# A change to a kernel

A Trainium2 kernel in Tile for eight cores. Each change is traced through the code before it is run; then its result is given, and at the end why.

## The inputs

From the reference program:

~~~python
kernel_name = 'mk_conv_seq_d2_conv_nchw128_r2_b4e403'
~~~

The reference program's inputs, by name, type and shape, before any split over the cores:

~~~text
x: bfloat16 [16, 64, 64, 64]
L0_conv_w1: bfloat16 [64, 64, 3, 3]
L0_conv_b1: bfloat16 [64]
L0_conv_w2: bfloat16 [64, 64, 3, 3]
L0_conv_b2: bfloat16 [64]
L1_conv_qkv_w: bfloat16 [192, 64]
L1_conv_o1_w: bfloat16 [64, 64]
L1_conv_o2_w: bfloat16 [64, 64]
L1_conv_kln_w: bfloat16 [8, 1, 8]
L1_conv_kln_b: bfloat16 [8, 1, 8]
L1_conv_vln_w: bfloat16 [8, 1, 8]
L1_conv_vln_b: bfloat16 [8, 1, 8]
~~~

## The kernel

This version passes the check below.

~~~python
import numpy as np
from concourse import mybir, bass
from concourse.masks import make_identity
from concourse.libnrt import PhysicalAddress, get_dma_mask_from_physical, logical_to_physical_core_id
ACTF = mybir.ActivationFunctionType
ALU = mybir.AluOpType
AX = mybir.AxisListType
BF = mybir.dt.bfloat16
F32 = mybir.dt.float32
ENG = mybir.EngineType
def input_shard_spec():
    return {"x": (("core_a", "core_b", "hbm"), None, None, None)}
def kernel(tc, ins, outs):
    nc = tc.nc
    out = outs[0]
    x = ins["x"]
    N = 4096
    idx = np.arange(128)
    eye = np.eye(128, dtype=np.float32)
    same = (idx[:, None] // 8 == idx[None, :] // 8).astype(np.float32)
    hm = (idx[:, None] % 64 // 8 == np.arange(8)[None, :]).astype(np.float32)
    gones = (idx[:, None] // 8 == np.arange(16)[None, :]).astype(np.float32)
    half = (idx[:, None] // 64 == idx[None, :] // 64).astype(np.float32)
    mats = nc.inline_tensor(np.concatenate([eye - same / 8.0, gones, half], axis=1).astype(np.float32))
    msk = nc.inline_tensor(np.concatenate([same[:, :64] / N, same[:, :64], hm], axis=1).astype(np.float32))
    with (
        tc.sbuf_pool(name="sb", bufs=1) as sb,
        tc.sbuf_pool(name="wk", bufs=2) as wk,
        tc.psum_pool(name="pp", bufs=1) as pp,
    ):
        zz = sb.tile([128, 512], BF, name="zz")
        nc.vector.memset(zz[:], 0.0)
        xs = [sb.tile([128, 34, 64], BF, name=f"xs{i}") for i in range(2)]
        nc.gpsimd.dma_start(out=xs[0][64:128, 0:18, :], in_=x[0][:, 31:49, :])
        ident = sb.tile([128, 128], BF, name="ident")
        make_identity(nc, ident[:])
        ident = ident[:]
        wn = sb.tile([128, 576], BF, name="wn")
        nc.sync.dma_start(out=wn[0:64, :], in_=ins["L0_conv_w1"].rearrange("o i a b -> o (i a b)"))
        nc.scalar.dma_start(out=wn[64:128, :], in_=ins["L0_conv_w2"].rearrange("o i a b -> o (i a b)"))
        nc.sync.dma_start(out=xs[0][0:64, 1:18, :], in_=x[0][:, 0:17, :])
        nc.sync.dma_start(out=xs[0][0:64, 18:34, :], in_=x[0][:, 17:33, :])
        nc.scalar.dma_start(out=xs[0][64:128, 18:33, :], in_=x[0][:, 49:64, :])
        nc.sync.dma_start(out=xs[1][0:64, 1:34, :], in_=x[1][:, 0:33, :])
        nc.sync.dma_start(out=xs[1][64:128, 0:33, :], in_=x[1][:, 31:64, :])
        warm = sb.tile([128, 1], F32, name="warm")
        nc.scalar.activation(warm[:], zz[:, 0:1], ACTF.Sqrt)
        bias_h = sb.tile([128, 2], BF, name="bias_h")
        for h in range(2):
            for j in range(2):
                nc.gpsimd.dma_start(out=bias_h[64 * h:64 * h + 64, j:j + 1], in_=ins[f"L0_conv_b{j + 1}"].rearrange("(a b) -> a b", b=1))
        mat = sb.tile([128, 272], BF, name="mat")
        nc.gpsimd.dma_start(out=mat[:], in_=mats[:])
        mk = sb.tile([128, 136], F32, name="mk")
        nc.gpsimd.dma_start(out=mk[:], in_=msk[:])
        qkvw = ins["L1_conv_qkv_w"].rearrange("(h t d) i -> t h d i", t=3, d=8)
        wvk = sb.tile([128, 2, 64], BF, name="wvk")
        lm = sb.tile([128, 2, 64], BF, name="lm")
        on2 = sb.tile([64, 2, 64], BF, name="on2")
        nc.gpsimd.dma_start(out=wvk[0:64, 0, :], in_=qkvw[2])
        nc.gpsimd.dma_start(out=wvk[64:128, 0, :], in_=qkvw[1])
        nc.gpsimd.dma_start(out=lm[0:64, 0, :], in_=ins["L1_conv_o1_w"][:, :])
        nc.gpsimd.dma_start(out=lm[64:128, 0, :], in_=qkvw[0])
        nc.gpsimd.dma_start(out=on2[:, 0, :], in_=ins["L1_conv_o2_w"][:, :])
        kb = sb.tile([64, 2, 64], BF, name="kb")
        for j, n in enumerate(("L1_conv_kln_w", "L1_conv_kln_b")):
            src = ins[n].rearrange("h a d -> a (h d)").broadcast_to((64, 64))
            nc.gpsimd.dma_start(out=kb[:, j, :], in_=src)
        colh = sb.tile([128, 2], BF, name="colh")
        for j, s in enumerate(("w", "b")):
            nc.gpsimd.dma_start(out=colh[0:64, j:j + 1], in_=ins[f"L1_conv_vln_{s}"].rearrange("h a d -> (h d) a"))
            nc.gpsimd.dma_start(out=colh[64:128, j:j + 1], in_=ins[f"L1_conv_kln_{s}"].rearrange("h a d -> (h d) a"))
        XT = [sb.tile([128, 34, 66], BF, name=f"XT{i}") for i in range(2)]
        T = [sb.tile([128, 66, 34], BF, name=f"T{i}") for i in range(2)]
        XF = [sb.tile([128, 32, 64], BF, name=f"XF{i}") for i in range(2)]
        OA = [sb.tile([128, 32, 64], BF, name=f"OA{i}") for i in range(2)]
        stage = [sb.tile([128, 8, 2048], BF, name=f"stage{i}") for i in range(2)]
        for i in range(2):
            nc.vector.memset(xs[i][0:64, 0:1, :], 0.0)
            nc.vector.memset(xs[i][64:128, 33:34, :], 0.0)
            for j in (0, 65):
                nc.vector.memset(XT[i][:, :, j:j + 1], 0.0)
                nc.vector.memset(T[i][:, j:j + 1, :], 0.0)
            nc.vector.memset(T[i][0:64, :, 0:1], 0.0)
            nc.vector.memset(T[i][64:128, :, 33:34], 0.0)
        MT = [sb.tile([128, 128], BF, name=f"MT{i}") for i in range(2)]
        o2bd = sb.tile([128, 128], BF, name="o2bd")
        nc.gpsimd.memset(o2bd[:], 0.0)
        rh = [sb.tile([128, 64], BF, name=f"rh{i}") for i in range(2)]
        centre_t = mat[:, 0:128]
        gones_t = mat[:, 128:144]
        half_t = mat[:, 144:272]
        W1 = sb.tile([128, 9, 64], BF, name="W1")
        W2 = sb.tile([128, 9, 64], BF, name="W2")
        bias = sb.tile([128, 2], F32, name="bias")
        nc.vector.tensor_copy(bias[:, 0:1], bias_h[:, 0:1])
        nc.vector.tensor_scalar(bias[:, 1:2], bias_h[:, 1:2], 1.0 / 3.0, None, op0=ALU.mult)
        def one(tag, shape, dt=F32):
            return pp.tile([128, *shape], dt, name=f"p{tag}", tag=f"p{tag}")
        def pair(n, shape):
            return [one(f"{n}{h}", shape) for h in "ab"]
        def small(n, shape, dt=F32):
            return one(f"s{n}", shape, dt)
        def spin(t, n):
            for _ in range(n):
                nc.tensor.matmul(t[:], zz[:, 0:128], zz[:], start=True, stop=True)
        def weights():
            pz = one("2a", [512])
            spin(pz, 6)
            for n, a, b in ((0, 0, 5), (1, 5, 9)):
                pw = small(n, [8, 128], BF)
                for t in range(a, b):
                    for c in range(2):
                        nc.tensor.transpose(pw[64 * c:64 * c + 64, t - a, :], wn[:, t:t + 568:9], ident)
                nc.scalar.copy(W1[:, a:b, :], pw[:, 0:b - a, 0:64])
                nc.vector.tensor_scalar(W2[:, a:b, :], pw[:, 0:b - a, 64:128], 1.0 / 3.0, None, op0=ALU.mult)
            nc.vector.tensor_copy(XT[1][:, :, 1:65], xs[1][:])
            for t in (wvk, lm, on2):
                nc.gpsimd.tensor_copy(t[:, 1, :], t[:, 0, :])
        nc.vector.tensor_copy(XT[0][:, 0:18, 1:65], xs[0][:, 0:18, :])
        nc.vector.tensor_copy(XT[0][:, 18:34, 1:65], xs[0][:, 18:34, :])
        b1 = bias[:, 0:1]
        b2 = bias[:, 1:2]
        TAPS = (3, 4, 5, 6, 7, 8, 0, 1, 2)
        def conv1(i, row, rows, n, mid=None):
            ps = pair(n, [16, 32])
            for k, t in enumerate(TAPS):
                if mid and k == 6:
                    mid()
                dy, dx = divmod(t, 3)
                for r in range(2):
                    for c in range(2):
                        nc.tensor.matmul(
                            ps[r][64 * c:64 * c + 64, 0:rows, :],
                            W1[64 * r:64 * r + 64, t, :],
                            XT[i][64 * r:64 * r + 64, row + dy:row + dy + rows, 32 * c + dx:32 * c + dx + 32],
                            start=(k == 0), stop=(k == 8),
                        )
            return lambda: conv1_out(i, row, rows, ps)
        def conv1_out(i, row, rows, ps):
            for r in range(2):
                lo = 32 * r + row + 1
                for o, s, cs, ci, co in (
                    (0, 0, 128, slice(0, 32), slice(1, 33)),
                    (0, 64, 64, slice(0, 1), slice(33, 34)),
                    (64, 0, 64, slice(31, 32), slice(0, 1)),
                ):
                    dst = T[i][o:o + cs, lo:lo + rows, co]
                    src = ps[r][s:s + cs, 0:rows, ci]
                    if r == 0:
                        nc.scalar.activation(dst, src, ACTF.Relu, bias=b1[s:s + cs], scale=1.0)
                    else:
                        nc.vector.tensor_scalar(dst, src, b1[s:s + cs], 0.0, op0=ALU.add, op1=ALU.max)
        def conv2_mm(i, n, row, rows, res, mid=None):
            ps = pair(n, [16, 32])
            if res:
                for r in range(2):
                    for c in range(2):
                        nc.tensor.matmul(ps[r][64 * c:64 * c + 64, 0:rows, :], ident[:, 64 * c:64 * c + 64], XT[i][:, row + 1:row + 1 + rows, 32 * r + 1:32 * r + 33], start=True, stop=False)
            for k, t in enumerate(TAPS):
                dy, dx = divmod(t, 3)
                if mid and k in mid:
                    mid[k]()
                for r in range(2):
                    for c in range(2):
                        lo = 32 * c + row + dy
                        nc.tensor.matmul(
                            ps[r][64 * c:64 * c + 64, 0:rows, :],
                            W2[64 * r:64 * r + 64, t, :],
                            T[i][64 * r:64 * r + 64, lo:lo + rows, dx:dx + 32],
                            start=(k == 0 and not res), stop=(k == 8),
                        )
            return ps
        def conv2(i, row, rows, n):
            conv2_out(i, row, rows, conv2_mm(i, n, row, rows, False))
        def conv2_out(i, row, rows, ps, res=False):
            lo = row + 1
            for r in range(2):
                xv = XT[i][:, lo:lo + rows, 32 * r + 1:32 * r + 33]
                if res:
                    nc.scalar.activation(xv, ps[r][:, 0:rows, :], ACTF.Identity, bias=b2, scale=1.0)
                    continue
                nc.vector.scalar_tensor_tensor(out=xv, in0=ps[r][:, 0:rows, :], scalar=b2, in1=xv, op0=ALU.add, op1=ALU.add)
            if row == 0:
                nc.vector.tensor_copy(XT[i][0:64, 33, 1:65], XT[i][64:128, 1, 1:65])
            if row + rows == 32:
                nc.vector.tensor_copy(XT[i][64:128, 0, 1:65], XT[i][0:64, 32, 1:65])
        def conv_last(i, n, row, rows, res=False):
            conv_last_out(i, row, rows, conv2_mm(i, n, row, rows, res), res)
        def conv_last_out(i, row, rows, ps, res=False):
            for r in range(2):
                dst = XF[i][:, row:row + rows, 32 * r:32 * r + 32]
                src = ps[r][:, 0:rows, :]
                if not res:
                    xv = XT[i][:, row + 1:row + 1 + rows, 32 * r + 1:32 * r + 33]
                    nc.vector.scalar_tensor_tensor(out=xv, in0=src, scalar=b2, in1=xv, op0=ALU.add, op1=ALU.add)
                    nc.vector.tensor_scalar(dst, xv, 0.0, None, op0=ALU.max)
                elif r == 0 or res == 2:
                    nc.scalar.activation(dst, src, ACTF.Relu, bias=b2, scale=1.0)
                else:
                    nc.vector.tensor_scalar(dst, src, b2, 0.0, op0=ALU.add, op1=ALU.max)
        def piece(i, conv, row, rows, n):
            if conv == 5:
                conv_last(i, n, row, rows)
            elif conv % 2 == 0:
                conv1(i, row, rows, n)()
            else:
                conv2(i, row, rows, n)
        def conv_round(i, rnd, n):
            conv, k = divmod(rnd, 2)
            piece(i, conv, 16 * k, 16, n)
        WVK = sb.tile([128, 128], BF, name="WVK")
        O1T = sb.tile([128, 64], BF, name="O1T")
        WQT = sb.tile([128, 64], BF, name="WQT")
        QB = sb.tile([128, 64], BF, name="QB")
        KD = sb.tile([128, 64], BF, name="KD")
        GT = sb.tile([128, 64], BF, name="GT")
        XQ = sb.tile([128, 2048], BF, name="XQ")
        Q = sb.tile([128, 64], F32, name="Q")
        WW = sb.tile([64, 64], F32, name="WW")
        BK = sb.tile([64, 64], BF, name="BK")
        rhc = sb.tile([128, 64], BF, name="rhc")
        col = sb.tile([128, 3], F32, name="col")
        bvm = sb.tile([64, 64], BF, name="bvm")
        def l1_setup(part):
            if part == 0:
                p = small(0, [128])
                nc.tensor.matmul(p[:], wvk[:].rearrange("p a b -> p (a b)"), centre_t, start=True, stop=True)
                nc.scalar.copy(WVK[:], p[:])
                p = small(1, [64])
                nc.tensor.matmul(p[:], on2[:].rearrange("p a b -> p (a b)"), ident[0:64, 0:64], start=True, stop=True)
                nc.scalar.copy(o2bd[0:64, 0:64], p[0:64, :])
                nc.scalar.copy(o2bd[64:128, 64:128], p[64:128, :])
            elif part == 1:
                p = small(0, [64])
                lmf = lm[:].rearrange("p a b -> p (a b)")
                nc.tensor.matmul(p[:], lmf[0:64], ident[0:64, 0:64], start=True, stop=True)
                nc.scalar.copy(O1T[:], p[:])
                nc.gpsimd.tensor_copy(QB[0:64, :], O1T[0:64, :])
                p = small(1, [64])
                nc.tensor.matmul(p[:], lmf[64:128], ident[64:128, 64:128], start=True, stop=True)
                nc.scalar.copy(WQT[:], p[:])
                nc.gpsimd.tensor_copy(col[:, 0:2], colh[:])
                nc.gpsimd.tensor_scalar(col[:, 2:3], col[:, 0:1], 1.0 / N, None, op0=ALU.mult)
                for j, dst in ((0, WW), (1, BK)):
                    nc.gpsimd.tensor_tensor(dst[:], kb[:, j, :], mk[0:64, 0:64], op=ALU.mult)
                    nc.gpsimd.tensor_scalar(dst[:], dst[:], col[0:64, 0:1], None, op0=ALU.mult)
                nc.gpsimd.tensor_scalar(bvm[:], mk[0:64, 64:128], col[0:64, 1:2], None, op0=ALU.mult)
                nc.gpsimd.tensor_copy(rhc[0:64, :], ident[0:64, 0:64])
            else:
                p = small(1, [64])
                nc.tensor.matmul(p[64:128, :], bvm[:], O1T[0:64, :], start=True, stop=True)
                nc.scalar.copy(Q[64:128, :], p[64:128, :])
                nc.gpsimd.tensor_copy(QB[64:128, :], Q[64:128, :])
                nc.gpsimd.tensor_scalar(KD[64:128, :], ident[64:128, 64:128], col[64:128, 1:2], None, op0=ALU.mult)
                nc.gpsimd.tensor_scalar(rhc[64:128, :], Q[64:128, :], col[64:128, 1:2], None, op0=ALU.mult)
        S, SQ, PK, SD, RR = {}, {}, {}, {}, {}
        def xchunk(i, q):
            return XF[i][:, 8 * q:8 * q + 8, :].rearrange("p a b -> p (a b)")
        def kv_cm(i, q, n, defer=False):
            xf = xchunk(i, q)
            cm = [one(t, [512]) for t in n] if isinstance(n, tuple) else pair(n, [512])
            for h in range(2):
                for c in range(2):
                    nc.tensor.matmul(cm[h][64 * c:64 * c + 64], WVK[64 * h:64 * h + 64, 64 * c:64 * c + 64], xf[64 * h:64 * h + 64, :], start=True, stop=True)
            sq = [wk.tile([128, 512], BF, name="sq", tag="sq", bufs=6) for _ in range(2)]
            SQ[i, q] = sq
            def square(h):
                nc.scalar.activation(sq[h][:], cm[h][:], ACTF.Square)
            if defer:
                return square
            square(0)
            square(1)
        def kv_pk(i, q, n, dve=(0, 0)):
            xf = xchunk(i, q)
            pk = pair(n, [4, 128])
            for s in range(4):
                for h in range(2):
                    for c in range(2):
                        m = 2 * s + c
                        nc.tensor.matmul(pk[h][64 * c:64 * c + 64, s, :], xf[64 * h:64 * h + 64, 64 * m:64 * m + 64], WVK[64 * h:64 * h + 64, :], start=True, stop=True)
            st = S[i, q]
            PK[i, q] = pk
            for h in range(2):
                if dve is None:
                    continue
                if dve[h]:
                    nc.vector.tensor_copy(st[:, 4 * h:4 * h + 4, 0:64], pk[h][:, :, 0:64])
                else:
                    nc.scalar.copy(st[:, 4 * h:4 * h + 4, 0:64], pk[h][:, :, 0:64])
        def kv_tok(i, q, n):
            xf = xchunk(i, q)
            pk = [one(t, [4, 128]) for t in n] if isinstance(n, tuple) else pair(n, [4, 128])
            for s in range(4):
                for h in range(2):
                    for c in range(2):
                        m = 2 * s + c
                        nc.tensor.matmul(pk[h][64 * c:64 * c + 64, s, :], xf[64 * h:64 * h + 64, 64 * m:64 * m + 64], WVK[64 * h:64 * h + 64, :], start=True, stop=True)
            st = wk.tile([128, 8, 144], BF, name="st", tag="st", bufs=4)
            S[i, q] = st
            sqt = wk.tile([128, 128, 8], BF, name="sqt", tag="sqt", bufs=2)
            for h in range(2):
                nc.scalar.activation(sqt[:, 64 * h:64 * h + 64, :].rearrange("p a d -> p (a d)"), pk[h][:].rearrange("p a b -> p (a b)"), ACTF.Square)
            a1 = wk.tile([128, 128, 4], F32, name="a1", tag="a1", bufs=2)
            nc.gpsimd.tensor_tensor(a1[:], sqt[:, :, 0:4], sqt[:, :, 4:8], op=ALU.add)
            a2 = wk.tile([128, 128, 2], F32, name="a2", tag="a2", bufs=2)
            nc.gpsimd.tensor_tensor(a2[:], a1[:, :, 0:2], a1[:, :, 2:4], op=ALU.add)
            ssq = wk.tile([128, 8, 16], F32, name="ssq", tag="ssq", bufs=2)
            nc.gpsimd.tensor_tensor(ssq[:].rearrange("p a (b o) -> p (a b) o", o=1), a2[:, :, 0:1], a2[:, :, 1:2], op=ALU.add)
            PK[i, q] = pk
            SQ[i, q] = ssq
        def tok_copy(i, q, dve=False):
            for h in range(2):
                cp = nc.vector.tensor_copy if dve and h else nc.scalar.copy
                cp(S[i, q][:, 4 * h:4 * h + 4, 0:128], PK[i, q][h][:])
        def tok_norm(i, q, defer=False):
            return kv_norm(i, q, S[i, q], SQ[i, q][:], None, defer)
        def kv_ss(i, q, n, eng=None, defer=False):
            eng = eng or nc.vector
            ssp = small(n, [8, 16])
            for h in range(2):
                for s in range(4):
                    nc.tensor.matmul(ssp[:, 4 * h + s, :], SQ[i, q][h][:, 128 * s:128 * s + 128], gones_t, start=True, stop=True)
            st = wk.tile([128, 8, 144], BF, name="st", tag="st", bufs=4)
            S[i, q] = st
            return kv_norm(i, q, st, ssp[:], eng, defer)
        def v_copy(i, q):
            for h in range(2):
                nc.scalar.copy(S[i, q][:, 4 * h:4 * h + 4, 0:64], PK[i, q][h][:, :, 0:64])
        def kv_norm(i, q, st, ss, eng=None, defer=False):
            eng = eng or nc.vector
            sd = wk.tile([128, 8, 16], F32, name="sd", tag="sd", bufs=3)
            SD[i] = sd
            nc.scalar.activation(sd[:], ss, ACTF.Sqrt, scale=1.0 / 7.0)
            sde = wk.tile([128, 8, 16], F32, name="sde", tag="sde", bufs=3)
            eng.tensor_scalar(sde[:], sd[:], 1e-5, None, op0=ALU.add)
            pr = wk.tile([128, 8, 8], F32, name="pr", tag="pr", bufs=3)
            eng.tensor_tensor(pr[:], sde[:, :, 0:8], sde[:, :, 8:16], op=ALU.mult)
            rr = wk.tile([128, 8, 8], F32, name="rr", tag="rr", bufs=3)
            def recip():
                nc.vector.reciprocal(rr[:], pr[:])
            def cols():
                nc.gpsimd.tensor_scalar(st[:, :, 136:144], sd[:, :, 0:8], 1e-5, None, op0=ALU.add)
                nc.gpsimd.tensor_tensor(st[:, :, 128:136], rr[:], sde[:, :, 8:16], op=ALU.mult)
            RR[i, q] = rr
            if defer:
                return recip, cols
            recip()
            cols()
        def kv_k(i, q, pool=None):
            st, pk, rr = S[i, q], PK.get((i, q)), RR[i, q]
            if pool:
                kk = st[:, :, 64:128].rearrange("p g (h d) -> p g h d", d=8)
                pool.tensor_tensor(kk, kk, rr[:].rearrange("p g (h o) -> p g h o", o=1).broadcast_to((128, 8, 8, 8)), op=ALU.mult)
                return
            for h in range(2):
                g = slice(4 * h, 4 * h + 4)
                nc.vector.tensor_tensor(
                    st[:, g, 64:128].rearrange("p g (h d) -> p g h d", d=8),
                    pk[h][:, :, 64:128].rearrange("p g (h d) -> p g h d", d=8),
                    rr[:, g, :].rearrange("p g (h o) -> p g h o", o=1).broadcast_to((128, 4, 8, 8)),
                    op=ALU.mult,
                )
        R = {}
        def r_chunk(i, q):
            if q == 0:
                R[i] = small(1, [80])
            for g in range(8):
                st = S[i, q]
                nc.tensor.matmul(R[i][:], st[:, g, 0:128], st[:, g, 64:144], start=(q == 0 and g == 0), stop=(q == 3 and g == 7))
        MM = {}
        def mix_a(i, last):
            Rt = R[i]
            t1 = wk.tile([64, 64], BF, name="t1", tag="t1")
            sv = wk.tile([128, 1], F32, name="sv", tag="sv")
            j8 = wk.tile([128, 8], F32, name="j8", tag="j8")
            o1s = wk.tile([64, 64], BF, name="o1s", tag="o1s")
            if last is not None:
                nc.scalar.activation(warm[:], last, ACTF.Gelu)
            nc.vector.scalar_tensor_tensor(out=j8[0:64], in0=Rt[0:64, 64:72], scalar=1.0, in1=mk[0:64, 128:136], op0=ALU.mult, op1=ALU.mult, accum_out=sv[0:64, 0:1])
            nc.vector.scalar_tensor_tensor(out=j8[64:128], in0=Rt[64:128, 72:80], scalar=col[64:128, 2:3], in1=mk[64:128, 128:136], op0=ALU.mult, op1=ALU.mult, accum_out=sv[64:128, 0:1])
            nc.vector.tensor_tensor(t1[:], Rt[0:64, 0:64], WW[:], op=ALU.mult)
            nc.vector.tensor_scalar(o1s[:], O1T[0:64, :], sv[0:64, 0:1], None, op0=ALU.mult)
            MM[i] = t1, o1s, sv
        def mix_g(i):
            t1, o1s, sv = MM[i]
            G = small(0, [64])
            nc.tensor.matmul(G[64:128, :], t1[:], O1T[0:64, :], start=True, stop=False)
            nc.tensor.matmul(G[64:128, :], BK[:], o1s[:], start=False, stop=True)
            nc.vector.scalar_tensor_tensor(out=rh[i][64:128, :], in0=Q[64:128, :], scalar=sv[64:128, 0:1], in1=G[64:128, :], op0=ALU.mult, op1=ALU.add)
        def mix_b(i):
            Mp = small(1, [2, 64])
            lmf = lm[:].rearrange("p a b -> p (a b)")
            nc.tensor.matmul(Mp[:], lmf, rhc[:].rearrange("p (o c) -> p o c", o=1).broadcast_to((128, 2, 64)), start=True, stop=False)
            nc.tensor.matmul(Mp[:], lmf[64:128], rh[i][64:128].rearrange("p (o c) -> p o c", o=1).broadcast_to((64, 2, 64)), start=False, stop=True)
            nc.vector.tensor_tensor(MT[i][:], Mp[:].rearrange("p a b -> p (a b)"), half_t, op=ALU.mult)
        def mix_q():
            Rt = R[1]
            t1 = wk.tile([64, 64], F32, name="tq", tag="tq")
            td = wk.tile([128, 64], BF, name="td", tag="td")
            sv = wk.tile([128, 1], F32, name="sv", tag="sv")
            j8 = wk.tile([128, 8], F32, name="j8", tag="j8")
            nc.vector.scalar_tensor_tensor(out=j8[0:64], in0=Rt[0:64, 64:72], scalar=1.0, in1=mk[0:64, 128:136], op0=ALU.mult, op1=ALU.mult, accum_out=sv[0:64, 0:1])
            nc.vector.scalar_tensor_tensor(out=j8[64:128], in0=Rt[64:128, 72:80], scalar=col[64:128, 2:3], in1=mk[64:128, 128:136], op0=ALU.mult, op1=ALU.mult, accum_out=sv[64:128, 0:1])
            nc.vector.tensor_tensor(t1[:], Rt[0:64, 0:64], WW[:], op=ALU.mult)
            nc.vector.scalar_tensor_tensor(out=td[64:128], in0=ident[64:128, 64:128], scalar=sv[64:128, 0:1], in1=KD[64:128], op0=ALU.mult, op1=ALU.add)
            nc.vector.scalar_tensor_tensor(out=td[0:64], in0=BK[:], scalar=sv[0:64, 0:1], in1=t1[:], op0=ALU.mult, op1=ALU.add)
            return td
        def mix_r(td):
            G = small(0, [64])
            for h in (0, 64):
                nc.tensor.matmul(G[h:h + 64, :], td[:], QB[:], start=True, stop=True)
            nc.vector.tensor_copy(GT[:], G[:])
        def xq(q, tag, copy=True):
            p = one(tag, [512])
            x = xchunk(1, q)
            for h in (0, 64):
                nc.tensor.matmul(p[h:h + 64], WQT[h:h + 64, :], x[h:h + 64, :], start=True, stop=True)
            if copy:
                nc.scalar.copy(XQ[:, 512 * q:512 * q + 512], p[:])
            return p
        UP = {}
        def u_o(lo, n, tag):
            p = one(tag, [512])[:, 0:n]
            x = XF[1][:].rearrange("p a b -> p (a b)")[:, lo:lo + n]
            for h in (0, 64):
                nc.tensor.matmul(p[h:h + 64], O1T[h:h + 64, :], x[h:h + 64, :], start=True, stop=False)
            UP[lo] = p
        def u_q(lo, n, tag):
            if lo not in UP:
                u_o(lo, n, tag)
            p = UP[lo]
            for h in (0, 64):
                nc.tensor.matmul(p[h:h + 64], GT[h:h + 64, :], XQ[h:h + 64, lo:lo + n], start=False, stop=True)
            g1 = wk.tile([128, 512], BF, name="g1", tag="g1", bufs=4)
            nc.scalar.activation(g1[:, 0:n], p, ACTF.Gelu)
            G1[1, lo] = g1
        G1 = {}
        def u_a(i, lo, n, tag):
            p = one(tag, [512])[:, 0:n]
            x = XF[i][:].rearrange("p a b -> p (a b)")[:, lo:lo + n]
            nc.tensor.matmul(p, MT[i][:], x, start=True, stop=True)
            g1 = wk.tile([128, 512], BF, name="g1", tag="g1", bufs=4)
            nc.scalar.activation(g1[:, 0:n], p, ACTF.Gelu)
            G1[i, lo] = g1
        def u_b(i, lo, n, tag, dve=False):
            p = one(tag, [512])[:, 0:n]
            x = XF[i][:].rearrange("p a b -> p (a b)")[:, lo:lo + n]
            oa = OA[i][:].rearrange("p a b -> p (a b)")[:, lo:lo + n]
            g1 = G1[i, lo][:, 0:n]
            if not dve:
                nc.tensor.matmul(p, ident, x, start=True, stop=False)
            nc.tensor.matmul(p, o2bd[:], g1, start=dve, stop=True)
            if dve:
                u2 = wk.tile([128, 512], F32, name="u2", tag="u2", bufs=2)
                nc.vector.tensor_tensor(u2[:], p, x, op=ALU.add)
                p = u2[:]
            nc.scalar.activation(oa, p, ACTF.Gelu)
        def ship(cc, i, pc, lo, n):
            oa = OA[i][:].rearrange("p a b -> p (a b)")[:, lo:lo + n]
            order = (1, 4, 2, 5, 6, 3, 7)
            for arm in tc.SwitchCoreId([ENG.Pool, ENG.SP], n=128):
                rank = arm.logical % 8
                root_l = arm.logical - rank
                def phys(r):
                    return logical_to_physical_core_id(root_l + r, arm.pa.node_id, trn_type="TRN2")
                root = phys(0)
                rpa = PhysicalAddress.from_phys(root, node_id=arm.pa.node_id)
                base = 7 * (2 * i + pc)
                if rank == 0:
                    cc.wait_entry_barrier(synchronizes=[stage[i][:, 0, lo:lo + n]])
                    def put(eng, img, src):
                        d = out[img].rearrange("c (a h) w -> a c (h w)", a=2)
                        eng.dma_start(out=d[:, :, lo:lo + n], in_=src)
                    put(nc.sync, i, oa)
                    for m, r in enumerate(order):
                        cnt = bin(get_dma_mask_from_physical(phys(r), root)).count("1")
                        cc.wait_inc(cc.sems[base + r - 1], cnt, acquire=[stage[i][:, r, lo:lo + n]])
                        put(nc.gpsimd if n <= 512 and m % 2 == 0 else nc.sync, 2 * r + i, stage[i][:, r, lo:lo + n])
                else:
                    mask = get_dma_mask_from_physical(arm.pa.phys, root)
                    cc.remote_dma(stage[i][:, rank, lo:lo + n], oa, remote_sem=cc.sems[base + rank - 1],
                                  pid=rpa.pnc, routing_id=rpa.rid, dma_engine_mask=mask)
        with tc.collective(replica_groups=[list(range(8))], shared_outs=[stage[0][:], stage[1][:]], sems=35) as cc:
            with tc.manual_schedule(engines={ENG.PE}):
                weights()
                fill = ((0, 0, 8), (0, 8, 12), (0, 20, 12), (1, 0, 12), (1, 12, 8), (1, 20, 12))
                n = 0
                for g in range(5):
                    conv_round(0, 2 * g, n % 3)
                    conv_round(0, 2 * g + 1, (n + 1) % 3)
                    piece(1, *fill[g], (n + 2) % 3)
                    n += 3
                    if g in (2, 3, 4):
                        l1_setup(g - 2)
                conv_round(0, 10, 0)
                piece(1, *fill[5], 1)
            with tc.manual_schedule(engines={ENG.PE, ENG.Activation, ENG.DVE, ENG.Pool}):
                psl = conv2_mm(0, 0, 16, 16, False, {2: lambda: kv_tok(0, 0, 2), 4: lambda: kv_tok(0, 1, ("s0", "s1"))})
                tok_copy(0, 0)
                tok_copy(0, 1)
                conv_last_out(0, 16, 16, psl)
                tok_norm(0, 0)
                conv_round(1, 4, 1)
                kv_k(0, 0, nc.vector)
                kv_tok(0, 2, 2)
                tok_copy(0, 2, True)
                ev = conv1(1, 16, 16, 0)
                ev()
                tok_norm(0, 1)
                kv_k(0, 1, nc.vector)
                kv_tok(0, 3, ("s0", "1a"))
                r_chunk(0, 0)
                tok_norm(0, 2)
                tok_copy(0, 3)
                kv_k(0, 2, nc.vector)
                ps6 = conv2_mm(1, 2, 0, 16, True)
                conv2_out(1, 0, 16, ps6, True)
                n3 = tok_norm(0, 3, True)
                ps7 = conv2_mm(1, 0, 16, 16, False)
                r_chunk(0, 1)
                r_chunk(0, 2)
                conv2_out(1, 16, 16, ps7)
                n3[0]()
                n3[1]()
                kv_k(0, 3, nc.vector)
                ev = conv1(1, 0, 16, 1)
                r_chunk(0, 3)
                ev()
                mix_a(0, SD[0][:, 0, 0:1])
                ev = conv1(1, 16, 16, 2, lambda: mix_g(0))
                mix_b(0)
                ev()
                psl = conv2_mm(1, 1, 0, 8, False)
                u_a(0, 0, 512, "0a")
                u_a(0, 512, 512, "0b")
                u_a(0, 1024, 512, "s0")
                u_a(0, 1536, 512, "s1")
                conv_last_out(1, 0, 8, psl)
                u_b(0, 0, 512, "2a", True)
                u_b(0, 512, 512, "2b", True)
                ship(cc, 0, 0, 0, 1024)
                u_b(0, 1024, 512, "s0")
                u_b(0, 1536, 512, "s1")
                ship(cc, 0, 1, 1024, 1024)
                conv_last(1, 0, 8, 8)
                nc.scalar.activation(warm[:], OA[0][:, 31, 63:64], ACTF.Sqrt, scale=0.0)
                psl = conv2_mm(1, 2, 16, 8, False, {6: lambda: kv_cm(1, 0, ("s0", "s1"))})
                conv_last_out(1, 16, 8, psl)
                N = {}
                def cm1():
                    N["sq1"] = kv_cm(1, 1, 0, True)
                    N["sq1"](0)
                def ss0():
                    N[0] = kv_ss(1, 0, 0, None, True)
                    N["sq1"](1)
                psl = conv2_mm(1, 1, 24, 8, True, {2: cm1, 5: ss0})
                conv_last_out(1, 24, 8, psl, 1)
                N[0][0]()
                kv_pk(1, 0, 2, None)
                N[1] = kv_ss(1, 1, 0, nc.gpsimd, True)
                N[0][1]()
                kv_k(1, 0)
                sq2 = kv_cm(1, 2, 0, True)
                sq2(0)
                v_copy(1, 0)
                sq2(1)
                N[1][0]()
                N[1][1]()
                kv_pk(1, 1, 1, None)
                kv_k(1, 1)
                spin(small(1, [512]), 3)
                sq3 = kv_cm(1, 3, 2, True)
                N[2] = kv_ss(1, 2, 0, None, True)
                N[2][0]()
                N[2][1]()
                sq3(0)
                sq3(1)
                kv_pk(1, 2, 0, None)
                kv_k(1, 2)
                r_chunk(1, 0)
                N[3] = kv_ss(1, 3, 0, None, True)
                v_copy(1, 1)
                v_copy(1, 2)
                N[3][0]()
                N[3][1]()
                r_chunk(1, 1)
                kv_pk(1, 3, 2, None)
                v_copy(1, 3)
                kv_k(1, 3)
                nc.scalar.activation(warm[:], S[1, 3][:, 7, 63:64], ACTF.Gelu)
                xq(0, "1a")
                xq(1, "1b")
                r_chunk(1, 2)
                r_chunk(1, 3)
                xq(2, "0a")
                N["q3"] = xq(3, "0b", False)
                td = mix_q()
                u_o(0, 256, "2a")
                u_o(256, 256, "2b")
                mix_r(td)
                nc.vector.tensor_copy(XQ[:, 1536:2048], N["q3"][:])
                u_o(512, 512, "1a")
                u_q(0, 256, "2a")
                u_q(256, 256, "2b")
                u_b(1, 0, 256, "0a")
                u_o(1024, 512, "1b")
                u_b(1, 256, 256, "s0")
                ship(cc, 1, 0, 0, 512)
                u_q(512, 512, "1a")
                u_q(1024, 512, "1b")
                u_b(1, 512, 512, "2a")
                ship(cc, 1, 1, 512, 512)
                u_q(1536, 512, "s1")
                u_b(1, 1024, 512, "2b")
                u_b(1, 1536, 512, "0b")
                ship(cc, 1, 2, 1024, 1024)
~~~

## The check

Each version is built for the chip and then run in the instruction-level simulator with its race detector on. The run must end, and the outputs must be finite and agree with the reference within bounds. A version can fail by a data race, a semaphore race, a deadlock, NaN or inf, wrong values, a read of memory that it has not written, or a refusal by the build. The simulator fills memory that was never written with NaN and refuses most reads of bytes that still belong to an earlier tile. Tile gives a tile its slot at its first write; tiles of one tag take their slots in the order in which the code first writes them, while other ready work may be reordered; a deadlock over slots is found when the kernel is built.

## Change 1, to the kernel above

~~~diff
--- before.py
+++ after.py
@@ -152,7 +152,7 @@
                     else:
                         nc.vector.tensor_scalar(dst, src, b1[s:s + cs], 0.0, op0=ALU.add, op1=ALU.max)
         def conv2_mm(i, n, row, rows, res, mid=None):
-            ps = pair(n, [16, 32])
+            ps = [one(t, [16, 32]) for t in n] if isinstance(n, tuple) else pair(n, [16, 32])
             if res:
                 for r in range(2):
                     for c in range(2):
@@ -273,7 +273,7 @@
             square(1)
         def kv_pk(i, q, n, dve=(0, 0)):
             xf = xchunk(i, q)
-            pk = pair(n, [4, 128])
+            pk = [one(t, [4, 128]) for t in n] if isinstance(n, tuple) else pair(n, [4, 128])
             for s in range(4):
                 for h in range(2):
                     for c in range(2):
@@ -288,7 +288,7 @@
                     nc.vector.tensor_copy(st[:, 4 * h:4 * h + 4, 0:64], pk[h][:, :, 0:64])
                 else:
                     nc.scalar.copy(st[:, 4 * h:4 * h + 4, 0:64], pk[h][:, :, 0:64])
-        def kv_tok(i, q, n):
+        def kv_tok(i, q, n, dve=False):
             xf = xchunk(i, q)
             pk = [one(t, [4, 128]) for t in n] if isinstance(n, tuple) else pair(n, [4, 128])
             for s in range(4):
@@ -300,14 +300,25 @@
             S[i, q] = st
             sqt = wk.tile([128, 128, 8], BF, name="sqt", tag="sqt", bufs=2)
             for h in range(2):
-                nc.scalar.activation(sqt[:, 64 * h:64 * h + 64, :].rearrange("p a d -> p (a d)"), pk[h][:].rearrange("p a b -> p (a b)"), ACTF.Square)
+                dst = sqt[:, 64 * h:64 * h + 64, :].rearrange("p a d -> p (a d)")
+                if dve:
+                    kv = st[:, 4 * h:4 * h + 4, 0:128]
+                    nc.vector.tensor_copy(kv, pk[h][:])
+                if dve and h:
+                    nc.vector.tensor_tensor(dst.rearrange("p (a b) -> p a b", a=4), kv, kv, op=ALU.mult)
+                else:
+                    nc.scalar.activation(dst, pk[h][:].rearrange("p a b -> p (a b)"), ACTF.Square)
+            PK[i, q] = pk
+            if dve:
+                return lambda: tok_tree(i, q, sqt)
+            tok_tree(i, q, sqt)
+        def tok_tree(i, q, sqt):
             a1 = wk.tile([128, 128, 4], F32, name="a1", tag="a1", bufs=2)
             nc.gpsimd.tensor_tensor(a1[:], sqt[:, :, 0:4], sqt[:, :, 4:8], op=ALU.add)
             a2 = wk.tile([128, 128, 2], F32, name="a2", tag="a2", bufs=2)
             nc.gpsimd.tensor_tensor(a2[:], a1[:, :, 0:2], a1[:, :, 2:4], op=ALU.add)
             ssq = wk.tile([128, 8, 16], F32, name="ssq", tag="ssq", bufs=2)
             nc.gpsimd.tensor_tensor(ssq[:].rearrange("p a (b o) -> p (a b) o", o=1), a2[:, :, 0:1], a2[:, :, 1:2], op=ALU.add)
-            PK[i, q] = pk
             SQ[i, q] = ssq
         def tok_copy(i, q, dve=False):
             for h in range(2):
@@ -317,7 +328,7 @@
             return kv_norm(i, q, S[i, q], SQ[i, q][:], None, defer)
         def kv_ss(i, q, n, eng=None, defer=False):
             eng = eng or nc.vector
-            ssp = small(n, [8, 16])
+            ssp = one(n, [8, 16])
             for h in range(2):
                 for s in range(4):
                     nc.tensor.matmul(ssp[:, 4 * h + s, :], SQ[i, q][h][:, 128 * s:128 * s + 128], gones_t, start=True, stop=True)
@@ -333,10 +344,11 @@
             SD[i] = sd
             nc.scalar.activation(sd[:], ss, ACTF.Sqrt, scale=1.0 / 7.0)
             sde = wk.tile([128, 8, 16], F32, name="sde", tag="sde", bufs=3)
-            eng.tensor_scalar(sde[:], sd[:], 1e-5, None, op0=ALU.add)
             pr = wk.tile([128, 8, 8], F32, name="pr", tag="pr", bufs=3)
-            eng.tensor_tensor(pr[:], sde[:, :, 0:8], sde[:, :, 8:16], op=ALU.mult)
             rr = wk.tile([128, 8, 8], F32, name="rr", tag="rr", bufs=3)
+            def scales():
+                eng.tensor_scalar(sde[:], sd[:], 1e-5, None, op0=ALU.add)
+                eng.tensor_tensor(pr[:], sde[:, :, 0:8], sde[:, :, 8:16], op=ALU.mult)
             def recip():
                 nc.vector.reciprocal(rr[:], pr[:])
             def cols():
@@ -344,7 +356,8 @@
                 nc.gpsimd.tensor_tensor(st[:, :, 128:136], rr[:], sde[:, :, 8:16], op=ALU.mult)
             RR[i, q] = rr
             if defer:
-                return recip, cols
+                return recip, cols, scales
+            scales()
             recip()
             cols()
         def kv_k(i, q, pool=None):
@@ -364,7 +377,7 @@
         R = {}
         def r_chunk(i, q):
             if q == 0:
-                R[i] = small(1, [80])
+                R[i] = one("1b" if i else "s1", [80])
             for g in range(8):
                 st = S[i, q]
                 nc.tensor.matmul(R[i][:], st[:, g, 0:128], st[:, g, 64:144], start=(q == 0 and g == 0), stop=(q == 3 and g == 7))
@@ -521,6 +534,7 @@
                 r_chunk(0, 1)
                 r_chunk(0, 2)
                 conv2_out(1, 16, 16, ps7)
+                n3[2]()
                 n3[0]()
                 n3[1]()
                 kv_k(0, 3, nc.vector)
@@ -539,77 +553,77 @@
                 conv_last_out(1, 0, 8, psl)
                 u_b(0, 0, 512, "2a", True)
                 u_b(0, 512, 512, "2b", True)
+                tree0 = kv_tok(1, 0, 1, True)
                 ship(cc, 0, 0, 0, 1024)
+                tree0()
                 u_b(0, 1024, 512, "s0")
                 u_b(0, 1536, 512, "s1")
                 ship(cc, 0, 1, 1024, 1024)
                 conv_last(1, 0, 8, 8)
                 nc.scalar.activation(warm[:], OA[0][:, 31, 63:64], ACTF.Sqrt, scale=0.0)
-                psl = conv2_mm(1, 2, 16, 8, False, {6: lambda: kv_cm(1, 0, ("s0", "s1"))})
-                conv_last_out(1, 16, 8, psl)
-                N = {}
+                conv_last(1, 2, 16, 8)
+                N = [tok_norm(1, 0, True)]
+                N[0][2]()
+                N[0][0]()
                 def cm1():
-                    N["sq1"] = kv_cm(1, 1, 0, True)
-                    N["sq1"](0)
-                def ss0():
-                    N[0] = kv_ss(1, 0, 0, None, True)
-                    N["sq1"](1)
-                psl = conv2_mm(1, 1, 24, 8, True, {2: cm1, 5: ss0})
+                    kv_cm(1, 1, 0)
+                def cm2():
+                    N.append(kv_cm(1, 2, 2, True))
+                    N[1](0)
+                psl = conv2_mm(1, ("s0", "s1"), 24, 8, True, {3: cm1, 7: cm2})
+                kv_k(1, 0, nc.gpsimd)
+                N[0][1]()
                 conv_last_out(1, 24, 8, psl, 1)
-                N[0][0]()
-                kv_pk(1, 0, 2, None)
-                N[1] = kv_ss(1, 1, 0, nc.gpsimd, True)
-                N[0][1]()
-                kv_k(1, 0)
-                sq2 = kv_cm(1, 2, 0, True)
-                sq2(0)
-                v_copy(1, 0)
-                sq2(1)
-                N[1][0]()
-                N[1][1]()
-                kv_pk(1, 1, 1, None)
+                n1 = kv_ss(1, 1, "1a", None, True)
+                kv_pk(1, 1, 0, None)
+                spin(one("1b", [512]), 3)
+                n1[2]()
+                N[1](1)
+                sq3 = kv_cm(1, 3, ("s0", "s1"), True)
+                sq3(0)
+                n2 = kv_ss(1, 2, "1a", None, True)
+                sq3(1)
+                kv_pk(1, 2, 2, None)
+                n1[0]()
                 kv_k(1, 1)
-                spin(small(1, [512]), 3)
-                sq3 = kv_cm(1, 3, 2, True)
-                N[2] = kv_ss(1, 2, 0, None, True)
-                N[2][0]()
-                N[2][1]()
-                sq3(0)
-                sq3(1)
-                kv_pk(1, 2, 0, None)
+                v_copy(1, 1)
+                n2[2]()
+                n2[0]()
+                r_chunk(1, 0)
+                n3 = kv_ss(1, 3, "1a", None, True)
+                kv_pk(1, 3, ("s0", "s1"), None)
+                n3[2]()
                 kv_k(1, 2)
-                r_chunk(1, 0)
-                N[3] = kv_ss(1, 3, 0, None, True)
-                v_copy(1, 1)
                 v_copy(1, 2)
-                N[3][0]()
-                N[3][1]()
-                r_chunk(1, 1)
-                kv_pk(1, 3, 2, None)
+                n1[1]()
+                n2[1]()
+                n3[0]()
+                n3[1]()
                 v_copy(1, 3)
                 kv_k(1, 3)
+                xq(0, "0a")
+                xq(1, "0b")
                 nc.scalar.activation(warm[:], S[1, 3][:, 7, 63:64], ACTF.Gelu)
-                xq(0, "1a")
-                xq(1, "1b")
+                r_chunk(1, 1)
                 r_chunk(1, 2)
+                xq(2, "2a")
+                q3 = xq(3, "2b", False)
                 r_chunk(1, 3)
-                xq(2, "0a")
-                N["q3"] = xq(3, "0b", False)
                 td = mix_q()
-                u_o(0, 256, "2a")
-                u_o(256, 256, "2b")
+                u_o(0, 256, "1a")
+                u_o(256, 256, "s1")
                 mix_r(td)
-                nc.vector.tensor_copy(XQ[:, 1536:2048], N["q3"][:])
-                u_o(512, 512, "1a")
-                u_q(0, 256, "2a")
-                u_q(256, 256, "2b")
-                u_b(1, 0, 256, "0a")
-                u_o(1024, 512, "1b")
+                nc.vector.tensor_copy(XQ[:, 1536:2048], q3[:])
+                u_o(512, 512, "0a")
+                u_q(0, 256, "1a")
+                u_q(256, 256, "s1")
+                u_b(1, 0, 256, "0b")
+                u_o(1024, 512, "2a")
                 u_b(1, 256, 256, "s0")
                 ship(cc, 1, 0, 0, 512)
-                u_q(512, 512, "1a")
-                u_q(1024, 512, "1b")
-                u_b(1, 512, 512, "2a")
+                u_q(512, 512, "0a")
+                u_q(1024, 512, "2a")
+                u_b(1, 512, 512, "1a")
                 ship(cc, 1, 1, 512, 512)
                 u_q(1536, 512, "s1")
                 u_b(1, 1024, 512, "2b")
~~~

### Trace

1. The hunks in order.
 - `conv2_mm` and `kv_pk` accept a tuple of PSUM tags.
 - `kv_tok` gains `dve`: DVE copies `pk` into `st`, DVE squares half 1, and the Pool tree moves to `tok_tree`, which is returned as a lambda.
 - `kv_ss` uses `one(n, ...)`, so `n` is a full tag.
 - `kv_norm` defers `sde` and `pr` into `scales`, now third in the tuple.
 - `R[i]` goes to tag `1b` for image 1 and stays on `s1` for image 0.
 - `n3[2]()` is added for image 0.
 - The image 1 tail is reordered: chunk 0 goes through `kv_tok`, chunks 1-3 through `kv_cm`/`kv_ss`/`kv_pk`, and most tags change.

2. PSUM space. Tags p0a, p0b, p1a, p1b, p2a, p2b, ps0 and ps1 at `bufs=1` fill 8 banks. `one("s0")` gives `ps0`, the same tag as `small(0)`, so no ninth tag appears. The widest new tile, `one("1b", [512])`, is 2048 bytes, one bank.

3. Does the split `kv_norm` leave a user without `sde`/`pr`? The non-deferred path runs `scales()`, `recip()`, `cols()`. Image 0 chunk 3 runs `n3[2]()`, `n3[0]()`, `n3[1]()`. Image 1 chunk 0 runs `N[0][2]()`, `N[0][0]()`, later `N[0][1]()`. Chunk 1 has `n1[2]`, `n1[0]`, `n1[1]`; chunk 2 `n2[2]`, `n2[0]`, `n2[1]`; chunk 3 `n3[2]`, `n3[0]`, `n3[1]`. Each `scales` precedes its `recip`, and each `recip` its `cols`.

4. `kv_tok(1, 0, 1, True)`. It reads `XF[1]` rows 0-7, written by `conv_last_out(1, 0, 8, psl)` just above. That call also reads out 1a and 1b, freeing them. `kv` is `[128, 4, 128]`, as is `pk[h]`; `dst` is 512 contiguous bf16 elements viewed as `a=4`, so element order matches the ACT path. The DVE product takes both inputs from the same SBUF bytes, hence one start quadrant. DVE and ACT both read bank 1a; the Trainium skill's PSUM page says two engines reading one bank × quadrant together collide, but both go through one Tile tile, whose same-bank accesses by two engines are serialised.

5. Could PE, ACT and DVE stall there? PE issues the two `u_b` matmuls on 2a and 2b, then the 16 per-half token matmuls. DVE has `conv_last_out`, two `u2` adds, then the copies. ACT has the `u_a` gelus, two `u_b` gelus, then the square. Each waits only on earlier items.

6. Pool order: `ship(cc, 0, 0, ...)`, then `tree0()`. On rank 0, Pool may sit in `cc.wait_inc` first. Ranks 1-7 send `OA[0]` columns 0-1023 from work preceding `tree0`, and their arm contains no wait on rank 0's later work. No cycle between cores follows. `SQ[1, 0]` and `S[1, 0]` are set before `tok_norm(1, 0, True)`.

7. Who fills `S[1, 0]`, 144 columns? Columns 0-127 come from the DVE copies; 64-127 are scaled in place by `kv_k(1, 0, nc.gpsimd)`; 128-143 come from `N[0][1]()`. Raw V with normalised K matches image 0. Pool's operands are `st` and `rr`, both in SBUF, so the PSUM prohibition for Pool is not touched. `PK[1, 0]` is not read after the copies and the square.

8. `N` is rebound to a list. `l1_setup` uses `1.0 / N`, but its calls finish in the first block, while `N` is 4096. `cm2` appends, making `N[1]` the square function before `N[1](0)` is called.

9. Tag walk, first part of the tail.
 - `conv_last(1, 0, 8, 8)` takes 0a/0b after the `u_a` gelus.
 - `conv_last(1, 2, 16, 8)` takes 2a/2b after the `u2` adds.
 - `conv2_mm(1, ("s0", "s1"), ...)` takes s0/s1 after the last `u_b` gelus of image 0.
 - Inside it, `cm1` takes 0a/0b after DVE has read them, and `cm2` takes 2a/2b likewise; neither waits for the open s0/s1 accumulation, which shares no bank with them.
 - `conv_last_out(1, 24, 8, psl, 1)` then empties s0/s1.

10. Middle part.
 - `kv_ss(1, 1, "1a")` follows the token tile's readers, and its squares are already earlier on ACT.
 - `kv_pk(1, 1, 0)` follows both `cm1` squares.
 - The spin takes 1b, whose last reader was the DVE copy.
 - `kv_cm(1, 3, ("s0", "s1"))` follows `conv_last_out`.
 - `kv_ss(1, 2, "1a")` needs `N[1](0)` and `N[1](1)`, both before it on ACT, and the first `ssp` released by its Sqrt.
 - `kv_pk(1, 2, 2)` needs those same squares.
 - `r_chunk(1, 0)` takes 1b after the write-only spin.
 - `kv_ss(1, 3, "1a")` needs `sq3(0)` and `sq3(1)`, already queued.
 - `kv_pk(1, 3, ("s0", "s1"))` needs them too.

 ACT order is Sqrt 1, square 2b, `sq3(0)`, Sqrt 2, `sq3(1)`, `v_copy(1, 1)`, Sqrt 3. No item needs PE work placed behind something that ACT blocks.

11. Can a rotating SBUF tag run out? `sq`: three pairs for six slots. `sd` and `sde`: three slots; when chunk 3 first writes, chunks 1 and 2 are live awaiting `n1[1]`/`n2[1]`, while chunk 0's last reader, `N[0][1]()`, is already queued: three live in all. `rr` is the same count; chunk 3's write at `n3[0]()` also follows `n1[1]` and `n2[1]`. `st`: four slots for image 1's four tiles, with image 0's read out by `r_chunk(0, 3)`.

12. Last part.
 - 0a/0b pass from `pk` of chunk 1 (read by `kv_k(1, 1)` and `v_copy(1, 1)`) to `xq(0)`/`xq(1)`.
 - 2a/2b pass from chunk 2's `pk` to `xq(2)`/`xq(3)`.
 - 1a goes from `ssp` to `u_o(0)`, and s1 from `pk` of chunk 3 to `u_o(256)`.
 - s0 goes from `pk` to `G`, then to `u_b(1, 256)` after the `GT` copy.
 - 0a goes to `u_o(512)` after ACT's XQ copy, and 2a to `u_o(1024)` likewise.
 - `u_b(1, 512)` on 1a follows the gelu of `u_q(0)`; `u_q(1536)` on s1 follows that of `u_q(256)`.
 - 2b is reused after the DVE copy of `q3`, and 0b after the gelu of `u_b(1, 0)`.

 `R[1]` stays alone in 1b until `mix_q`, so no other group's `start=True` clears its bits mid-sum.

13. Does `r_chunk(1, 1..3)` read unwritten columns? For each chunk `v_copy` writes 0-63, `kv_k` 64-127, and `cols` 128-143, all coded before the first `r_chunk(1, 1)`. That closes it. `XQ` is filled by three ACT copies and the DVE copy before `u_q(1536)`.

14. Weighing. The riskiest new access is the shared read of `pk[0]` together with the DVE product feeding the Pool tree; the tile tracking and the matching shapes close it. The next risk, a slot cycle on 1a/1b or s0/s1, closes because each previous tile's last reader is coded before the next first write. The bf16 rounding before half 1's square is of the size already used for K in image 0. The forecast is a pass.

Verdict before the run: it passes the check (chance of passing: 90 in 100).

### Result

The version passed the check.

## Why change 1 passed

A near version read memory that it had not written, or went out of bounds:

~~~text
concourse.bass_interp.WorkerFailure: Worker process crashed during simulation: 3 (exit code 1), 8 (exit code 1)
Worker 3 raised RuntimeError: Attempt to read data for sbuf tensor st_1601 (id: 95) accessed memory that's potentially conflicting with
- st_1025 (line 299, id: 49)
(The other workers' errors are in this exception's `raised`, and on stderr.)
~~~

From that version to this one:

~~~diff
--- before.py
+++ after.py
@@ -573,6 +573,7 @@
                 psl = conv2_mm(1, ("s0", "s1"), 24, 8, True, {3: cm1, 7: cm2})
                 kv_k(1, 0, nc.gpsimd)
+                N[0][1]()
                 conv_last_out(1, 24, 8, psl, 1)
-                n1 = kv_ss(1, 1, "1a", nc.gpsimd, True)
+                n1 = kv_ss(1, 1, "1a", None, True)
                 kv_pk(1, 1, 0, None)
                 spin(one("1b", [512]), 3)
@@ -595,5 +596,4 @@
                 kv_k(1, 2)
                 v_copy(1, 2)
-                N[0][1]()
                 n1[1]()
                 n2[1]()
~~~

The place where this most easily breaks is the tail of `S[1, 0]`. `r_chunk(1, 0)` reads `st[:, g, 64:144]`, and only `cols()` writes columns 128-143: `st[:, :, 136:144]` and `st[:, :, 128:136]`. Here `N[0][1]()` stands right after `kv_k(1, 0, nc.gpsimd)`, ahead of `r_chunk(1, 0)`, so the matmuls have a write to depend on.

The near version called it only after `v_copy(1, 2)`, which comes after `r_chunk(1, 0)`. No earlier write of those columns existed for the read to wait on. The tag `st` has `bufs=4`, and `S[1, 0]` is its fifth tile, so it likely sits in the slot of `S[0, 0]`. The message fits: a read of `st_1601` met bytes of `st_1025`. `st_1601` must be `S[1, 0]`, the only `st` tile of the near version with columns read ahead of their write in the code. That `st_1025` is `S[0, 0]` is likely, since the message gives only its line, 299, which is the `st` line of `kv_tok`.

The second difference, `nc.gpsimd` to `None` in chunk 1's `kv_ss`, moves `scales` to DVE and does not touch those columns; alone it was not run.

The deciding rule comes from the message and the check's text: most reads of bytes still belonging to an earlier tile are refused, and the message shows such a refusal. The kernel before the change also called `N[0][1]()` ahead of `r_chunk(1, 0)`.

On a chip. No chip run of this version is shown, and a pass in the simulator leaves that open.

The trace in hindsight. The forecast was right. Step 7 names the decisive writer, "128-143 come from `N[0][1]()`", but never sets it before `r_chunk(1, 0)`; step 13 checks only `r_chunk(1, 1..3)`, so the riskiest order stayed unclosed.

Step 5, "the 16 per-half token matmuls", is right as a total: 4 × 2 × 2 is 16 in all, 8 per half.

Step 6, "Pool may sit in `cc.wait_inc` first": the call only declares a count and holds no engine. In that ship `n` is 1024, so the dependent output DMAs go to `nc.sync`.

The pass settles the doubts over slots, banks and tags in the simulator.

To carry over. When a deferred writer such as `cols` is moved in a reordered schedule, check for each consumer, the first one included, that every column it reads is written earlier in the code, above all when the tile reuses a slot.
